# A change to a kernel

A Trainium2 kernel in raw Bass. Each change is traced through the code before it is run; then its result is given, and at the end why.

## The inputs

From the reference program:

~~~python
kernel_name = 'mk_flamingo_gated_d1_seqx_r4_15c073'
~~~

The reference program's inputs, by name, type and shape:

~~~text
x: float32 [4, 1024, 256]
ctx_1024: float32 [4, 77, 256]
fside_1xSxS2_0: float32 [1, 1024, 77]
g_xattn: float32 [1]
g_ffn: float32 [1]
L0_xattn_W1: float32 [256, 256]
L0_xattn_b1: float32 [256]
L0_xattn_W2: float32 [256, 256]
L0_xattn_b2: float32 [256]
L0_ffn_router_w: float32 [256, 8]
L0_ffn_router_b: float32 [8]
L0_ffn_w1: float32 [8, 256, 2048]
L0_ffn_w2: float32 [8, 1024, 256]
~~~

## The kernel

This version passes the check below. Parts that the changes do not touch are left out, as marked.

~~~python
from contextlib import ExitStack
import concourse.bass as bass
from concourse import mybir
FP32 = mybir.dt.float32
FP32R = mybir.dt.float32r
I32 = mybir.dt.int32
FP16 = mybir.dt.float16
ALU = mybir.AluOpType
ACT = mybir.ActivationFunctionType
AX = mybir.AxisListType
P = 128
def flamingo_block(nc, x, ctx_kv, mask, g_xattn, g_ffn, w1, b1, w2, b2, router_w, router_b, e_w1, e_w2, out):
    B, S, D = x.shape
    KEYS = ctx_kv.shape[1]
    E, _, F2 = e_w1.shape
    F = F2 // 2
    DC = D // P
    NG = S // P
    N = B * S
    NT = N // P
    KB = B * KEYS
    EPS = 1e-5
    SCALE = float(D) ** -0.5
    XW = D + E
    ROW = XW + 2
    KW = KEYS + E
    MIN_TILES = 3
    PIECES = 3
    PW = F2
    EW = PIECES * PW
    MAXT = NT + MIN_TILES * (E - 1)
# ... lines 32 to 42 stand in the diff
    out_rows = out.rearrange("b s d -> (b s) d")
    rows = nc.dram_tensor("residual_rows", (N, ROW), FP32).ap()
    rows_gate = rows.rearrange("(b s p) c -> b p s c", b=B, p=P)[:, :, :, D:D + 1]
    rows_groups = rows.rearrange("(b s p) c -> s p b c", b=B, p=P)
    e_w1_pieces = e_w1.rearrange("e (k p) n -> (e k) p n", p=P)
    e_w2_pieces = e_w2.rearrange("e (c p) n -> e p c n", p=P)
    with ExitStack() as top:
        def buffers(stack, make):
            return lambda name, shape, dt=FP32: stack.enter_context(make(name, shape, dt))
        sb = buffers(top, nc.sbuf_tensor)
        def sem(name):
            return top.enter_context(nc.semaphore(name))
# ... lines 55 to 57 left out
        ident = sb("ident", [P, P])
        tanh_g = sb("tanh_g", [P, 2])
        idx_gather = sb("idx_gather", [P, COLS], I32)
        idx_scatter = sb("idx_scatter", [P, COLS], I32)
        tables = sb("tables", [4, P], I32)
        tile_expert, tile_first, tile_piece, last_sorted = (tables[r:r + 1, :] for r in range(4))
        part1 = ExitStack()
# ... lines 65 to 76 stand in the diff
        keys_t = sb1("keys_t", [P, DC, B, KW])
        values = sb1("values", [KEYS, B, XW])
        router_c = sb1("router_c", [P, DC, E])
        router_b_all = sb1("router_b_all", [P, E])
        bn1 = sb1("bn1", [P, NG, B, 6])
        mv1 = sb1("mv1", [P, NG, B, 2])
        rstd1 = sb1("rstd1", [P, NG, B])
        bn2 = sb1("bn2", [P, 2, B, 6])
        mv2 = sb1("mv2", [P, 2, B, 2])
        rstd2 = sb1("rstd2", [P, NG, B])
        var_eps1 = sb1("var_eps1", [P, NG, B])
        var_eps2 = sb1("var_eps2", [P, 2, B])
        minus_half = sb1("minus_half", [P, 3 * B])
        x_t = sb1("x_t", [P, 2, DC, B * P])
        masked = sb1("masked", [P, 2, B, KEYS])
        neg_max = sb1("neg_max", [P, 2, B])
        probs = sb1("probs", [P, 2, B, KEYS])
        prob_sum = sb1("prob_sum", [P, 2, B])
        prob_inv = sb1("prob_inv", [P, 2, B])
        probs_t = sb1("probs_t", [KEYS, 2, B * P])
# ... lines 97 to 116 stand in the diff
        b1_in = sb0("b1_in", [P, DC])
        b2_in = sb0("b2_in", [P, DC])
        bq = sb0("bq", [P, DC])
        bq_wide = sb0("bq_wide", [P, DC, P])
        router_in = sb0("router_in", [P, DC, E])
        mean_of = sb0("mean_of", [P, P])
        gates_in = sb0("gates_in", [P, 2])
        kp_t = sb0("kp_t", [P, DC, KB])
        prep.close()
        sbr = buffers(part1, nc.sbuf_tensor)
        onehot = sbr("onehot", [P, E, NT], FP16)
        work_a = sbr("work_a", [P, NT, E])
        work_b = sbr("work_b", [P, NT, E])
        work_e = sbr("work_e", [P, NT, E])
        best = sbr("best", [P, NT])
        first = sbr("first", [P, NT])
        gate = sbr("gate", [P, NT])
        cum = sbr("cum", [P, E * NT])
        counts_i = sbr("counts_i", [P, E], I32)
        tiles_i = sbr("tiles_i", [P, E], I32)
        tiles_f = sbr("tiles_f", [P, E])
# ... lines 138 to 144 stand in the diff
        tab_w = sbr("tab_w", [P, 2, E])
        tab_k = sbr("tab_k", [P, 3])
        tab = sbr("tab", [P, 4])
        ps_xt = [ps1(f"ps_xt{k}", [P, B * P]) for k in range(DC)]
        ps_s = [ps1(f"ps_s{k}", [P, 512]) for k in range(2)]
        ps_p = ps1("ps_p", [P, 512])
        ps_o = [ps1(f"ps_o{k}", [P, 512]) for k in range(3)]
        ps_l = ps_o[2]
        part1.close()
        part2 = ExitStack()
        sb2 = buffers(part2, nc.sbuf_tensor)
        ps2 = buffers(part2, nc.psum_tensor)
        idx_now = sb2("idx_now", [P, 2], I32)
        x_sorted = sb2("x_sorted", [P, ROW])
        x_norm = sb2("x_norm", [P, D])
# ... lines 160 to 166 left out
        out_tile = sb2("out_tile", [P, D])
# ... lines 168 to 170 left out
        py = ps2("py", [P, HALF])
        px = ps2("px", [P, HALF])
        part2.close()
        w2_loaded = sem("w2_loaded")
        w1_loaded = sem("w1_loaded")
        ctx_loaded = sem("ctx_loaded")
        b_loaded = sem("b_loaded")
        gates_loaded = sem("gates_loaded")
        router_loaded = sem("router_loaded")
# ... lines 180 to 186 stand in the diff
        w2t_psum = sem("w2t_psum")
        w2t_ready = sem("w2t_ready")
        ctxt_psum = sem("ctxt_psum")
        ctxt_ready = [sem(f"ctxt_ready{k}") for k in range(DC)]
        router_mean_psum = sem("router_mean_psum")
        router_c_ready = sem("router_c_ready")
        w1c_step = sem("w1c_step")
        m_psum = sem("m_psum")
        mc_psum = sem("mc_psum")
        mc_ready = sem("mc_ready")
        bq_step = sem("bq_step")
# ... lines 198 to 200 left out
        bias_psum = sem("bias_psum")
        keys_psum = sem("keys_psum")
        keys_ready = sem("keys_ready")
        values_ready = sem("values_ready")
        vr_psum = sem("vr_psum")
        vr_ready = sem("vr_ready")
# ... lines 207 to 211 left out
        bias_ready = sem("bias_ready")
# ... lines 213 to 228 left out
        bn2_ready = sem("bn2_ready")
        mv2_ready = sem("mv2_ready")
        route_step = sem("route_step")
        route_pool = sem("route_pool")
        centered = sem("centered")
        gate_exp = sem("gate_exp")
        onehot_ready = sem("onehot_ready")
# ... lines 236 to 243 stand in the diff
        lists_step = sem("lists_step")
        lists_ready = sem("lists_ready")
        tables_ready = sem("tables_ready")
        w_hi_ready = sem("w_hi_ready")
        w_ready = sem("w_ready")
        idx_now_ready = sem("idx_now_ready")
        gathered = sem("gathered")
# ... lines 251 to 254 left out
        xlo_ready = sem("xlo_ready")
        up_psum = [sem(f"up_psum{j}") for j in range(2)]
        silu_ready = [sem(f"silu_ready{j}") for j in range(2)]
        hidden_ready = [sem(f"hidden_ready{j}") for j in range(2)]
        ht_psum = [sem(f"ht_psum{j}") for j in range(2)]
        hhi_ready = [sem(f"hhi_ready{j}") for j in range(2)]
        hlo_ready = [sem(f"hlo_ready{j}") for j in range(2)]
# ... lines 262 to 269 stand in the diff
        block = top.enter_context(nc.Block())
        @block.sync
        def _(sp):
# ... lines 273 to 279 stand in the diff
                    sp.wait_ge(piece_loaded, 16 * k)
                at = staging[:, k * PW:(k + 1) * PW]
                if k < DC:
# ... lines 283 to 295 stand in the diff
                    sp.dma_start(rows_gate[b], gate[:].rearrange("p (s b o) -> p s b o", b=B, o=1)[:, :, b]).then_inc(gate_stored, 16)
            for p in range(PIECES, E * PIECES):
                e, k = divmod(p, PIECES)
                sp.wait_ge(w_ready, p + 1 - PIECES)
                sp.wait_ge(piece_loaded, 16 * p)
                at = staging[:, k * PW:(k + 1) * PW]
                if k < DC:
                    sp.dma_start(at, e_w1_pieces[e * DC + k]).then_inc(piece_loaded, 16)
                else:
                    sp.dma_start(at.rearrange("p (c n) -> p c n", n=D), e_w2_pieces[e]).then_inc(piece_loaded, 16)
        @block.gpsimd
        def _(pool):
            step = [0]
            def link(instruction):
                step[0] += 1
                instruction.then_inc(pool_step, 1)
                pool.wait_ge(pool_step, step[0])
            link(nc.gpsimd.memset(ident[:], 0.0))
            nc.gpsimd.affine_select(out=ident[:], in_=ident[:], compare_op=ALU.not_equal, fill=1.0, base=0,
                                    pattern=[[-1, P]], channel_multiplier=1).then_inc(consts_ready, 1)
            nc.gpsimd.memset(mean_of[:], 1.0 / D)
            nc.gpsimd.memset(minus_half[:], -0.5).then_inc(consts_ready, 1)
            nc.gpsimd.memset(restart[:], 1.0)
            link(nc.gpsimd.memset(not_before[:], 0.0))
            nc.gpsimd.memset(restart[:, :, 0], 0.0)
# ... lines 321 to 330 stand in the diff
                nc.gpsimd.iota(token_of[:, :, h * (B // 2):(h + 1) * (B // 2)], [[P, NG], [S, B // 2]],
                               base=h - (1 - h) * (N // 2), channel_multiplier=1,
                               allow_small_or_imprecise_dtypes=True).then_inc(consts_ready, 1)
            def norm1(first_group, end_group):
                n = (end_group - first_group) * B
                at = slice(first_group, end_group)
                pool.wait_ge(mv1_ready, end_group)
                link(nc.gpsimd.tensor_scalar(var_eps1[:, at], mv1[:, at, :, 1], EPS, None, ALU.add))
                nc.gpsimd.tensor_tensor(out=rstd1[:, at], in0=var_eps1[:, at],
                                        in1=minus_half[:, 0:n].rearrange("p (g b) -> p g b", b=B),
                                        op=ALU.pow).then_inc(rstd1_ready, end_group - first_group)
            def mask1(g):
                if g == 0:
                    pool.wait_ge(mask_loaded, 16)
                    pool.wait_ge(bias_ready, 1)
                if g >= 2:
                    pool.wait_ge(masked_ready, g - 1)
                nc.gpsimd.tensor_tensor(out=mask_c[:, g % 2], in0=bias_c[:].rearrange("p (b k) -> p b k", b=B),
                                        in1=mask_in[:, g:g + 1, :].to_broadcast([P, B, KEYS]),
                                        op=ALU.add).then_inc(mask_c_ready, 1)
            def norm2(g):
                r = g % 2
# ... lines 353 to 362 stand in the diff
                nc.gpsimd.tensor_tensor(out=logits[:, g * B:(g + 1) * B], in0=logit_tmp[:],
                                        in1=router_b_all[:].unsqueeze(1).to_broadcast([P, B, E]),
                                        op=ALU.add).then_inc(logits_ready, 1)
            def low0(c):
                pool.wait_ge(w_hi_ready, c + 1)
                at = slice(c * W_CHUNK, (c + 1) * W_CHUNK)
                lo = nc.gpsimd.tensor_tensor(out=w_lo[:, at], in0=staging[:, at], in1=w_hi[:, at].bitcast(FP32),
# ... lines 370 to 388 stand in the diff
            def last_row(t):
                return N - 1 if isinstance(t, int) else pool.snap((t >> 6) + (N - 1))
            pool.wait_ge(gate_stored, 16 * B)
            pool.wait_ge(lists_ready, 1)
            for t in range(3):
                if t:
# ... lines 395 to 442 left out
        def _(act):
# ... lines 444 to 452 left out
            nc.scalar.copy(ctx_t[:, 0], ps_s[0][:, 0:KB]).then_inc(ctxt_ready[0], 1)
            act.wait_ge(gates_loaded, 32)
            nc.scalar.activation(tanh_g[:], gates_in[:], ACT.Tanh).then_inc(tanh_ready, 1)
# ... lines 456 to 465 left out
            act.wait_ge(bq_step, 1)
            nc.scalar.activation(kp_t[:, 0], ps_o[0][:, 0:KB], ACT.Identity, bias=bq[:, 0:1]).then_inc(kp_ready[0], 1)
            copy_xt(0)
            act.wait_ge(keys_psum, 1)
            nc.scalar.mul(keys_t[:, 0, :, 0:KEYS], ps_p[:, 0:KB].rearrange("p (b k) -> p b k", b=B), SCALE
                          ).then_inc(keys_ready, 1)
            def high0(c):
                if c % 2 == 0:
                    act.wait_ge(piece_loaded, 16 * (c // 2 + 1))
                at = slice(c * W_CHUNK, (c + 1) * W_CHUNK)
                nc.scalar.copy(w_hi[:, at], staging[:, at]).then_inc(w_hi_ready, 1)
            def copy_pt(g):
# ... lines 478 to 480 left out
                nc.scalar.copy(probs_t[:, g % 2], ps_p[0:KEYS, :]).then_inc(pt_ready, 1)
            def softmax(g):
# ... lines 483 to 487 left out
                for b in range(B):
                    last = nc.scalar.activation(probs[:, r, b], masked[:, r, b], ACT.Exp, bias=neg_max[:, r, b:b + 1],
                                                accum_out=prob_sum[:, r, b:b + 1])
                last.then_inc(probs_ready, 1)
            for i in range(NG + 1):
                if i + 1 < NG:
                    copy_xt(i + 1)
                if 0 <= i - 1 < NG:
                    copy_pt(i - 1)
                if i < NG:
                    softmax(i)
                if i < N_CHUNK:
# ... lines 500 to 513 stand in the diff
            last_tile = act.value_load(last_sorted[:, 0:1], min_val=E * MIN_TILES - 1, max_val=MAXT - 1)
            total = act.snap(last_tile + 1)
            def x_high(t):
                act.wait_ge(xt_psum, t + 1)
                nc.scalar.copy(xt_hi[:], px[:, 0:D].rearrange("p (k n) -> p k n", k=DC)).then_inc(xhi_ready, 1)
            def residual_copy(t):
                act.wait_ge(gathered, t * 16 + 16)
# ... lines 521 to 534 left out
            def tile(t, start):
# ... lines 536 to 541 left out
                first = act.value_load(tile_first[:, bass.ds(t, 1)], min_val=0, max_val=MAXT)
                h_high(t, 0, start)
                with act.If(piece > 0):
                    slot = ((piece // PIECES) & 1) * EW
                    src = (piece % PIECES) * PW
                    act.wait_ge(down_psum[1], first + 1)
# ... lines 548 to 555 left out
        def _(dve):
            def stats1(g):
                dve.wait_ge(x_loaded[g], 16)
                for b in range(B):
                    last = nc.vector.bn_stats(bn1[:, g, b], x_all[:, g, b, 0:D])
                last.then_inc(bn1_ready, 1)
                dve.wait_ge(bn1_ready, g + 1)
                for b in range(B):
                    last = nc.vector.bn_aggr(mv1[:, g, b], bn1[:, g, b])
                last.then_inc(mv1_ready, 1)
            dve.wait_ge(w2t_psum, 1)
            nc.vector.tensor_copy(w2_t[:], ps_o[0][:].rearrange("p (c d) -> p c d", c=DC)).then_inc(w2t_ready, 1)
            dve.wait_ge(w1_loaded, 16)
            nc.vector.tensor_reduce(w1_mean[:, 0], w1_in[:], AX.X, ALU.add).then_inc(w1c_step, 1)
            dve.wait_ge(w1c_step, 1)
            nc.vector.tensor_scalar(w1_mean[:, 1], w1_mean[:, 0], 1.0 / D, None, ALU.mult).then_inc(w1c_step, 1)
            dve.wait_ge(w1c_step, 2)
            nc.vector.tensor_tensor(out=w1_c[:], in0=w1_in[:], in1=w1_mean[:, 1].unsqueeze(2).to_broadcast([P, DC, D]),
                                    op=ALU.subtract).then_inc(w1c_step, 1)
            dve.wait_ge(ctxt_psum, 1)
            nc.vector.tensor_copy(ctx_t[:, 1], ps_s[1][:, 0:KB]).then_inc(ctxt_ready[1], 1)
            dve.wait_ge(router_mean_psum, 1)
# ... lines 578 to 607 stand in the diff
                dve.wait_ge(scores_psum, g + 1)
                dve.wait_ge(mask_c_ready, g + 1)
                if g >= 2:
                    dve.wait_ge(probs_ready, g - 1)
                dve.wait_ge(rstd1_ready, g + 1)
                for b in range(B):
                    last = nc.vector.scalar_tensor_tensor(out=masked[:, r, b], in0=scored[:, b, 0:KEYS],
                                                          scalar=rstd1[:, g, b:b + 1], in1=mask_c[:, r, b],
                                                          op0=ALU.mult, op1=ALU.add)
                last.then_inc(masked_ready, 1)
                nc.vector.tensor_copy(x_all[:, g, :, D:XW], scored[:, :, KEYS:KW]).then_inc(x_logits_ready, 1)
                dve.wait_ge(masked_ready, g + 1)
                nc.vector.tensor_reduce(neg_max[:, r], masked[:, r], AX.X, ALU.max, negate=True).then_inc(max_ready, 1)
            def invert_sums(g):
                r = g % 2
                dve.wait_ge(probs_ready, g + 1)
                nc.vector.reciprocal(prob_inv[:, r], prob_sum[:, r]).then_inc(inv_ready, 1)
                dve.wait_ge(inv_ready, g + 1)
# ... lines 626 to 644 stand in the diff
                    dve.wait_ge(rstd2_ready, g - 1)
                for b in range(B):
                    last = nc.vector.bn_aggr(mv2[:, r, b], bn2[:, r, b])
                last.then_inc(mv2_ready, 1)
            for i in range(NG + 2):
                if i < NG:
                    mask_and_max(i)
                if 0 <= i - 2 < NG:
# ... lines 653 to 661 stand in the diff
                instruction.then_inc(route_step, 1)
                dve.wait_ge(route_step, step[0])
            def over_experts(v):
                return v.unsqueeze(2).to_broadcast([P, NT, E])
            def over_tiles(v):
                return v.unsqueeze(1).to_broadcast([P, NT, E])
            dve.wait_ge(logits_ready, NG)
            dve.wait_ge(consts_ready, 4)
            link(nc.vector.tensor_reduce(best[:], logits[:], AX.X, ALU.max))
            nc.vector.tensor_tensor(out=work_b[:], in0=logits[:], in1=over_experts(best[:]), op=ALU.subtract
                                    ).then_inc(centered, 1)
            dve.wait_ge(centered, 1)
# ... lines 674 to 681 stand in the diff
            nc.vector.tensor_scalar(gate[:], recip[:], tanh_g[:, 1:2], None, ALU.mult).then_inc(gate_ready, 1)
            nc.vector.memset(bounds[:, 0:1], 0.0)
            cum_et = cum[:].rearrange("p (e t) -> p e t", t=NT)
            wa = work_a[:].rearrange("p t e -> p (t e)")
            wa_et = wa.rearrange("p (e t) -> p e t", t=NT)
            dve.wait_ge(ranks_psum, 1)
            link(nc.vector.tensor_tensor_scan(cum[:], restart[:].rearrange("p e t -> p (e t)"), ps_xt[1][:, 0:E * NT],
                                              0.0, ALU.mult, ALU.add))
            link(nc.vector.tensor_scalar(counts_i[:], cum_et[:, :, NT - 1], float(P - 1), None, ALU.add))
            link(nc.vector.tensor_scalar(tiles_i[:], counts_i[:], 7, None, ALU.arith_shift_right))
            link(nc.vector.tensor_scalar(tiles_f[:], tiles_i[:], float(MIN_TILES), None, ALU.max))
            link(nc.vector.tensor_tensor_scan(bounds[:, 1:E + 1], restart[:, 0, 1:E + 1], tiles_f[:], 0.0, ALU.mult,
                                              ALU.add))
            nc.vector.tensor_scalar(shift[:], bounds[:, 0:E], float(P), None, ALU.mult)
            link(nc.vector.tensor_tensor(out=wa, in0=cum[:], in1=ps_xt[0][:, 0:E * NT], op=ALU.add))
            link(nc.vector.tensor_tensor(out=wa_et, in0=wa_et, in1=shift[:].unsqueeze(2).to_broadcast([P, E, NT]),
                                         op=ALU.add))
            link(nc.vector.tensor_tensor(out=wa_et, in0=wa_et, in1=onehot[:], op=ALU.mult))
            with nc.allow_low_precision(reason="one whole number and zeros"):
                link(nc.vector.tensor_reduce(pos_i[:, 0], wa_et.rearrange("p e t -> p t e"), AX.X, ALU.add))
            nc.vector.tensor_scalar(pos_i[:, 1], pos_i[:, 0], 7, None, ALU.arith_shift_right)
# ... lines 703 to 715 stand in the diff
                                           in1=past_hole[:], op0=ALU.add, op1=ALU.subtract).then_inc(lists_ready, 1)
            nc.vector.tensor_scalar(empty[:], ps_s[0][:, 0:COLS], 0.0, float(N), ALU.is_equal, ALU.mult
                                    ).then_inc(lists_ready, 1)
            dve.wait_ge(lists_ready, 2)
            nc.vector.tensor_tensor(out=idx_scatter[:], in0=idx_gather[:], in1=empty[:], op=ALU.add).then_inc(lists_ready, 1)
            link(nc.vector.tensor_scalar(tab_w[:, 0], bounds[:, 0:E], part_iota[:], None, ALU.is_le))
            link(nc.vector.tensor_tensor(out=tab_w[:, 1], in0=tab_w[:, 0], in1=bounds[:, 0:E], op=ALU.mult))
            nc.vector.tensor_reduce(tab_k[:, 0:1], tab_w[:, 0], AX.X, ALU.add)
            link(nc.vector.tensor_reduce(tab[:, 1:2], tab_w[:, 1], AX.X, ALU.max))
            link(nc.vector.tensor_tensor(out=tab_k[:, 1:2], in0=part_iota[:], in1=tab[:, 1:2], op=ALU.subtract))
            link(nc.vector.scalar_tensor_tensor(out=tab_k[:, 2:3], in0=tab_k[:, 0:1], scalar=float(PIECES),
                                                in1=tab_k[:, 1:2], op0=ALU.mult, op1=ALU.add))
            link(nc.vector.scalar_tensor_tensor(out=tab_k[:, 2:3], in0=tab_k[:, 1:2], scalar=float(PIECES),
                                                in1=tab_k[:, 2:3], op0=ALU.is_lt, op1=ALU.mult))
            nc.vector.tensor_scalar(tab[:, 0:1], tab_k[:, 0:1], -1.0, None, ALU.add)
            nc.vector.tensor_scalar(tab[:, 3:4], bounds[:, E:E + 1], -1.0, None, ALU.add)
            nc.vector.scalar_tensor_tensor(out=tab[:, 2:3], in0=tab_k[:, 2:3], scalar=float(E * PIECES),
                                           in1=tab_k[:, 2:3], op0=ALU.is_lt, op1=ALU.mult).then_inc(tab_ready, 1)
            def norm(t):
# ... lines 735 to 737 left out
                nc.vector.tensor_scalar(x_norm[:], x_sorted[:, 0:D], x_sorted[:, XW + 1:XW + 2], x_sorted[:, XW:XW + 1],
                                        ALU.mult, ALU.subtract).then_inc(xnorm_ready, 1)
            def x_low(t):
                dve.wait_ge(xhi_ready, t + 1)
                nc.vector.tensor_tensor(out=xt_lo[:], in0=px[:, 0:D].rearrange("p (k n) -> p k n", k=DC),
                                        in1=xt_hi[:].bitcast(FP32), op=ALU.subtract).then_inc(xlo_ready, 1)
            def multiply(t, j, start):
# ... lines 745 to 747 left out
                nc.vector.tensor_tensor(out=hidden[:, j], in0=pg[j][:], in1=silu[:, j], op=ALU.mult
# ... lines 749 to 753 left out
            def finish(t):
# ... lines 755 to 757 left out
                nc.vector.scalar_tensor_tensor(out=out_tile[:], in0=py[:, 0:D], scalar=residual[:, bass.ds((t & (RES - 1)) * RW + D, 1)],
                                               in1=residual[:, bass.ds((t & (RES - 1)) * RW, D)], op0=ALU.mult,
# ... lines 760 to 781 left out
        def _(pe):
            mm = nc.tensor.matmul
            def transpose_tokens(g):
                pe.wait_ge(x_loaded[g], 16)
                if g:
                    pe.wait_ge(xt1_ready, g)
                for k in range(DC):
                    for b in range(B):
                        last = nc.tensor.transpose(ps_xt[k][:, b * P:(b + 1) * P], x_all[:, g, b, k * P:(k + 1) * P],
                                                   ident[:])
                last.then_inc(xt1_psum, 1)
            pe.wait_ge(consts_ready, 1)
            pe.wait_ge(w2_loaded, 16)
            for k in range(DC):
                for oc in range(DC):
                    last = nc.tensor.transpose(ps_o[0][:, k * D + oc * P:k * D + (oc + 1) * P],
                                               w2_in[:, oc, k * P:(k + 1) * P], ident[:])
            last.then_inc(w2t_psum, 1)
            pe.wait_ge(ctx_loaded, 16)
            for dc in range(DC):
                for b in range(B):
                    last = nc.tensor.transpose(ps_s[dc][:, b * KEYS:(b + 1) * KEYS], ctx_in[:, b, dc * P:(dc + 1) * P],
                                               ident[0:KEYS, 0:KEYS])
            last.then_inc(ctxt_psum, 1)
            pe.wait_ge(router_loaded, 16)
            pe.wait_ge(consts_ready, 2)
            for k in range(DC):
                last = mm(ps_xt[0][:, 0:E], mean_of[:], router_in[:, k], start=k == 0, stop=k == DC - 1)
# ... lines 810 to 812 left out
            for dc in range(DC):
                for k in range(DC):
                    last = mm(ps_p[:, dc * D:(dc + 1) * D], w1_in[:, k, dc * P:(dc + 1) * P], w2_t[:, k], start=k == 0,
# ... lines 816 to 818 left out
            for oc in range(DC):
                for k in range(DC):
                    last = mm(ps_l[:, E + oc:E + oc + 1], w2_t[:, k, oc * P:(oc + 1) * P], b1_in[:, k:k + 1],
# ... lines 822 to 826 left out
            for oc in range(DC):
                for k in range(DC):
                    last = mm((ps_o[0], ps_s[0])[oc][:, 0:KB], m_t[:, k, oc * P:(oc + 1) * P], ctx_t[:, k], start=k == 0,
                              stop=k == DC - 1)
            last.then_inc(kp_psum, 1)
            pe.wait_ge(w1c_step, 3)
            for oc in range(DC):
                for k in range(DC):
                    last = mm(ps_o[1][:, oc * D:(oc + 1) * D], w2_t[:, k, oc * P:(oc + 1) * P], w1_c[:, k], start=k == 0,
                              stop=k == DC - 1)
# ... lines 837 to 848 stand in the diff
            for dc in range(DC):
                for k in range(DC):
                    last = mm((ps_p, ps_o[1])[dc][:, 0:KB], m_c[:, k, dc * P:(dc + 1) * P], kp_t[:, k], start=k == 0,
                              stop=k == DC - 1)
            last.then_inc(keys_psum, 1)
            pe.wait_ge(bq_step, 2)
            for k in range(DC):
                last = mm(ps_s[1][:, 0:KB], bq_wide[:, k], kp_t[:, k], start=k == 0, stop=k == DC - 1)
            last.then_inc(bias_psum, 1)
            def transpose_probs(g):
# ... lines 859 to 861 left out
                for b in range(B):
                    last = nc.tensor.transpose(ps_p[0:KEYS, b * P:(b + 1) * P], probs[:, g % 2, b], ident[:])
                last.then_inc(pt_psum, 1)
            def scores(g):
# ... lines 866 to 869 left out
                for b in range(B):
                    for k in range(DC):
                        last = mm(ps_s[g % 2][:, b * KW:(b + 1) * KW], x_t[:, g % 2, k, b * P:(b + 1) * P],
                                  keys_t[:, k, b], start=k == 0, stop=k == DC - 1)
                last.then_inc(scores_psum, 1)
            def attend(g):
                pe.wait_ge(pt_ready, g + 1)
                for b in range(B):
                    if B * g + b >= 3:
# ... lines 879 to 893 stand in the diff
                    attend(i - 2)
            pe.wait_ge(onehot_ready, 1)
            pe.wait_ge(consts_ready, 4)
            hot = onehot[:].rearrange("p e t -> p (e t)")
# ... lines 898 to 908 stand in the diff
            def transpose_x(t):
                pe.wait_ge(xnorm_ready, t + 1)
                for k in range(DC):
                    last = nc.tensor.transpose(px[:, k * P:(k + 1) * P], x_norm[:, k * P:(k + 1) * P], ident[:])
                last.then_inc(xt_psum, 1)
            def up(t, j, slot):
# ... lines 915 to 917 left out
                for k in range(DC):
                    for xt, ws in ((xt_hi, (w_hi, w_lo)), (xt_lo, (w_hi,))):
                        for w in ws:
                            for ps, col in ((pa[j], j * HALF), (pg[j], F + j * HALF)):
                                last = mm(ps[:], xt[:, k], w[:, bass.ds(slot + (k * PW + col), HALF)], start=n == 0,
# ... lines 923 to 932 left out
            def down(t, j, slot):
                n = 0
                for c in range(HC):
                    for ht, ws in ((ht_hi, (w_hi, w_lo)), (ht_lo, (w_hi,))):
                        for w in ws:
                            last = mm(py[:, 0:D], ht[:, j, c * P:(c + 1) * P],
                                      w[:, bass.ds(slot + (DC * PW + (j * HC + c) * D), D)],
# ... lines 940 to 999 left out
~~~

## The check

Each version is built for the chip and then run in the instruction-level simulator with its race detector on. The run must end, and the outputs must be finite and agree with the reference within bounds. A version can fail by a data race, a semaphore race, a deadlock, NaN or inf, wrong values, a read of memory that it has not written, or a refusal by the build. The simulator fills memory that was never written with NaN and refuses most reads of bytes that still belong to an earlier tile.

## Change 1, to the kernel above

~~~diff
--- before.py
+++ after.py
@@ -32,11 +32,10 @@
     COLS = MAXT + 2
     HALF = 512
     HC = HALF // P
-    HOT = 8
-    ACT_HOT = 8
+    HT = NT // 2
     RES = 4
     RW = D + 1
-    assert N <= 4096 and B % 2 == 0 and (NT - ACT_HOT) % HOT == 0
+    assert N <= 4096 and B % 2 == 0
     assert DC == 2 and F == 2 * HALF and (F // P) * D == PW and D * F2 == DC * P * PW
     x_groups = x.rearrange("b (s p) d -> s p b d", p=P)
     mask_groups = mask.rearrange("a (s p) k -> p (a s) k", p=P)
@@ -65,12 +64,13 @@
         sb1 = buffers(part1, nc.sbuf_tensor)
         ps1 = buffers(part1, nc.psum_tensor)
         x_stack = ExitStack()
-        x_all = buffers(x_stack, nc.sbuf_tensor)("x_all", [P, NG, B, XW])
+        x_all = buffers(x_stack, nc.sbuf_tensor)("x_all", [P, NG, B, ROW])
         x_stack.close()
-        slot_hot = sb1("slot_hot", [P, NT, P], FP16)
-        col_hot = sb1("col_hot", [P, NT, COLS], FP16)
-        sb1("x_rest", [P, NG * B * XW - NT * (P + COLS) // 2])
-        x_row = sb1("x_row", [P, 2, B, ROW])
+        slot_iota = sb1("slot_iota", [P, P, NT], FP16)
+        col_iota = sb1("col_iota", [P, COLS, NT], FP16)
+        slot_hot = sb1("slot_hot", [P, P, NT], FP16)
+        col_hot = sb1("col_hot", [P, COLS, NT], FP16)
+        sb1("x_rest", [P, NG * B * ROW - NT * (P + COLS)])
         mask_in = sb1("mask_in", [P, NG, KEYS])
         mask_c = sb1("mask_c", [P, 2, B, KEYS])
         bias_c = sb1("bias_c", [P, KB])
@@ -97,20 +97,15 @@
         logits = sb1("logits", [P, NT, E])
         not_before = sb1("not_before", [P, P], FP16)
         ones = sb1("ones", [P, P], FP16)
-        one_col = sb1("one_col", [P, 1])
         restart = sb1("restart", [P, E, NT], FP16)
-        slot_iota = sb1("slot_iota", [P, P], FP16)
-        col_iota = sb1("col_iota", [P, COLS], FP16)
         expert_m8 = sb1("expert_m8", [P, E])
-        token_v = sb1("token_v", [P, NT])
+        token_v = sb1("token_v", [P, NT], FP16)
         part_iota = sb1("part_iota", [P, 1])
         logit_tmp = sb1("logit_tmp", [P, B, E])
         prep = ExitStack()
         sb0 = buffers(prep, nc.sbuf_tensor)
         ctx_in = sb0("ctx_in", [KEYS, B, D])
-        rows_flat = x_row[:].rearrange("p r b c -> p (r b c)")
-        w1_in, w2_in, w1_c, w2_t = (rows_flat[:, k * DC * D:(k + 1) * DC * D].rearrange("p (c d) -> p c d", c=DC)
-                                    for k in range(4))
+        w1_in, w2_in, w1_c, w2_t = (sb0(name, [P, DC, D]) for name in ("w1_in", "w2_in", "w1_c", "w2_t"))
         w1_mean = sb0("w1_mean", [P, 2, DC])
         ctx_t = sb0("ctx_t", [P, DC, KB])
         m_t, m_c = (x_t[:, 1, k].rearrange("p (c d) -> p c d", c=DC) for k in range(2))
@@ -138,7 +133,7 @@
         bounds = sbr("bounds", [P, E + 1])
         shift = sbr("shift", [P, E])
         pos_i = sbr("pos_i", [P, 3, NT], I32)
-        pos_f = sbr("pos_f", [P, 2, NT])
+        pos_f = sbr("pos_f", [P, 2, NT], FP16)
         recip = sbr("recip", [P, NT])
         past_hole = sbr("past_hole", [P, COLS])
         empty = sbr("empty", [P, COLS])
@@ -180,7 +175,7 @@
         router_b_loaded = sem("router_b_loaded")
         mask_loaded = sem("mask_loaded")
         x_loaded = [sem(f"x_loaded{g}") for g in range(NG)]
-        rows_stored = [sem(f"rows_stored{i}") for i in range(2)]
+        rows_stored = sem("rows_stored")
         piece_loaded = sem("piece_loaded")
         consts_ready = sem("consts_ready")
         tanh_ready = sem("tanh_ready")
@@ -236,8 +231,7 @@
         ranks_psum = sem("ranks_psum")
         pos_ready = sem("pos_ready")
         gate_ready = sem("gate_ready")
-        act_distance = sem("act_distance")
-        act_slot_hot = sem("act_slot_hot")
+        iotas_ready = sem("iotas_ready")
         hot_ready = sem("hot_ready")
         logits_ready = sem("logits_ready")
         gate_stored = sem("gate_stored")
@@ -262,8 +256,8 @@
         down_psum = [sem(f"down_psum{j}") for j in range(2)]
         out_ready = sem("out_ready")
         scattered = sem("scattered")
-        NB = (NT - ACT_HOT) // HOT
         W_CHUNK = PW // 2
+        EARLY = 5
         QUARTERS = 4
         QW = PW // QUARTERS
         N_CHUNK = PIECES * PW // W_CHUNK
@@ -273,7 +267,7 @@
             sp.dma_start(w2_in[:], w2.rearrange("(c p) d -> p c d", p=P)).then_inc(w2_loaded, 16)
             sp.dma_start(ctx_in[:], ctx_kv.rearrange("b k d -> k b d")).then_inc(ctx_loaded, 16)
             sp.dma_start(w1_in[:], w1.rearrange("(c p) d -> p c d", p=P)).then_inc(w1_loaded, 16)
-            for g in range(4):
+            for g in range(NG):
                 sp.dma_start(x_all[:, g, :, 0:D], x_groups[g]).then_inc(x_loaded[g], 16)
             for k in range(PIECES):
                 if k:
@@ -283,13 +277,10 @@
                     sp.dma_start(at, e_w1_pieces[k]).then_inc(piece_loaded, 16)
                 else:
                     sp.dma_start(at.rearrange("p (c n) -> p c n", n=D), e_w2_pieces[0]).then_inc(piece_loaded, 16)
-                for g in range(4 + 2 * k, min(6 + 2 * k, NG)):
-                    sp.dma_start(x_all[:, g, :, 0:D], x_groups[g]).then_inc(x_loaded[g], 16)
             for g in range(NG):
                 sp.wait_ge(rstd2_ready, g + 1)
-                sp.dma_start(rows_groups[g], x_row[:, g % 2]).then_inc(rows_stored[g % 2], 16)
-            for i in range(2):
-                sp.wait_ge(rows_stored[i], 16 * (NG // 2))
+                sp.dma_start(rows_groups[g], x_all[:, g]).then_inc(rows_stored, 16)
+            sp.wait_ge(rows_stored, 16 * NG)
             sp.wait_ge(gate_ready, 1)
             with nc.allow_non_contiguous_dma(reason="one gate per row"):
                 for b in range(B):
@@ -321,10 +312,7 @@
             nc.gpsimd.affine_select(out=not_before[:], in_=not_before[:], compare_op=ALU.is_gt, fill=-1.0, base=0,
                                     pattern=[[1, P]], channel_multiplier=-1)
             nc.gpsimd.memset(ones[:], 1.0)
-            nc.gpsimd.memset(one_col[:], 1.0)
             nc.gpsimd.iota(part_iota[:], [[0, 1]], base=0, channel_multiplier=1, allow_small_or_imprecise_dtypes=True)
-            nc.gpsimd.iota(slot_iota[:], [[1, P]], base=0, channel_multiplier=0, allow_small_or_imprecise_dtypes=True)
-            nc.gpsimd.iota(col_iota[:], [[1, COLS]], base=0, channel_multiplier=0, allow_small_or_imprecise_dtypes=True)
             nc.gpsimd.iota(expert_m8[:], [[1, E]], base=-E, channel_multiplier=0, allow_small_or_imprecise_dtypes=True)
             token_of = token_v[:].rearrange("p (g b) -> p g b", b=B)
             for h in range(2):
@@ -353,10 +341,10 @@
                 pool.wait_ge(mv2_ready, g + 1)
                 link(nc.gpsimd.tensor_scalar(var_eps2[:, r], mv2[:, r, :, 1], EPS, None, ALU.add))
                 link(nc.gpsimd.tensor_tensor(out=rstd2[:, g], in0=var_eps2[:, r], in1=minus_half[:, 0:B], op=ALU.pow))
-                nc.gpsimd.tensor_copy(x_row[:, r, :, XW + 1], rstd2[:, g])
-                nc.gpsimd.tensor_tensor(out=x_row[:, r, :, XW], in0=mv2[:, r, :, 0], in1=rstd2[:, g],
+                nc.gpsimd.tensor_copy(x_all[:, g, :, XW + 1], rstd2[:, g])
+                nc.gpsimd.tensor_tensor(out=x_all[:, g, :, XW], in0=mv2[:, r, :, 0], in1=rstd2[:, g],
                                         op=ALU.mult).then_inc(rstd2_ready, 1)
-                link(nc.gpsimd.tensor_tensor(out=logit_tmp[:], in0=x_row[:, r, :, D:XW],
+                link(nc.gpsimd.tensor_tensor(out=logit_tmp[:], in0=x_all[:, g, :, D:XW],
                                              in1=rstd2[:, g].unsqueeze(2).to_broadcast([P, B, E]), op=ALU.mult))
                 if g == 0:
                     pool.wait_ge(router_b_loaded, 16)
@@ -370,19 +358,26 @@
                                              op=ALU.subtract)
                 if c % 2:
                     lo.then_inc(w_ready, 1)
-            norm1(0, 1)
-            norm1(1, 2)
+            for g in range(EARLY - 1):
+                norm1(g, g + 1)
             mask1(0)
             mask1(1)
+            norm1(EARLY - 1, EARLY)
             for i in range(NG + 2):
                 if 2 <= i + 1 < NG:
                     mask1(i + 1)
-                if 2 * i + 4 <= NG:
-                    norm1(2 * i + 2, 2 * i + 4)
+                if i < NG - EARLY:
+                    norm1(EARLY + i, EARLY + i + 1)
                 if 0 <= i - 2 < NG:
                     norm2(i - 2)
                 if 0 <= i - 1 < N_CHUNK:
                     low0(i - 1)
+                if i == NG - 1:
+                    pool.wait_ge(rows_stored, 16 * 3)
+                    nc.gpsimd.iota(slot_iota[:], [[1, P], [0, NT]], base=0, channel_multiplier=0,
+                                   allow_small_or_imprecise_dtypes=True)
+                    nc.gpsimd.iota(col_iota[:], [[1, COLS], [0, NT]], base=0, channel_multiplier=0,
+                                   allow_small_or_imprecise_dtypes=True).then_inc(iotas_ready, 1)
             def gather_rows(t, index):
                 pool.indirect_dma_start(x_sorted[:], None, rows, bass.IndirectOffsetOnAxis(ap=index, axis=0),
                                         bounds_check=last_row(t), oob_is_err=False).then_inc(gathered, 16)
@@ -500,14 +495,6 @@
                     high0(i)
             act.wait_ge(centered, 1)
             nc.scalar.activation(work_e[:], work_b[:], ACT.Exp).then_inc(gate_exp, 1)
-            act.wait_ge(pos_ready, 1)
-            act.wait_ge(consts_ready, 4)
-            for t in range(NT - ACT_HOT, NT):
-                last = nc.scalar.activation(slot_hot[:, t], slot_iota[:], ACT.Abs, bias=pos_f[:, 1, t:t + 1], scale=-1.0)
-            last.then_inc(act_distance, 1)
-            act.wait_ge(act_distance, 1)
-            batch = slot_hot[:, NT - ACT_HOT:NT]
-            nc.scalar.activation(batch, batch, ACT.Relu, bias=one_col[:], scale=-1.0).then_inc(act_slot_hot, 1)
             act.wait_ge(tab_psum, 1)
             nc.scalar.copy(tables[:], ps_p[0:4, 0:P]).then_inc(tables_ready, 1)
             act.wait_ge(tables_ready, 1)
@@ -578,30 +565,35 @@
             nc.vector.tensor_tensor(out=router_c[:], in0=router_in[:],
                                     in1=ps_xt[0][:, 0:E].unsqueeze(1).to_broadcast([P, DC, E]),
                                     op=ALU.subtract).then_inc(router_c_ready, 1)
+            dve.wait_ge(router_c_ready, 1)
+            nc.vector.tensor_copy(keys_t[:, :, :, KEYS:KW],
+                                  router_c[:].unsqueeze(2).to_broadcast([P, DC, B, E])).then_inc(keys_ready, 1)
             stats1(0)
+            stats1(1)
             dve.wait_ge(bq_psum, 1)
             nc.vector.tensor_tensor(out=bq[:], in0=ps_l[:, E:E + DC], in1=b2_in[:], op=ALU.add).then_inc(bq_step, 1)
             dve.wait_ge(bq_step, 1)
             nc.vector.tensor_copy(bq_wide[:], bq[:].unsqueeze(2).to_broadcast([P, DC, P])).then_inc(bq_step, 1)
+            stats1(2)
             dve.wait_ge(kp_psum, 1)
             nc.vector.tensor_scalar(kp_t[:, 1], ps_s[0][:, 0:KB], bq[:, 1:2], None, ALU.add).then_inc(kp_ready[1], 1)
-            dve.wait_ge(mc_psum, 1)
-            nc.vector.tensor_copy(m_c[:], ps_o[1][:].rearrange("p (c d) -> p c d", c=DC)).then_inc(mc_ready, 1)
-            stats1(1)
             dve.wait_ge(tanh_ready, 1)
             dve.wait_ge(ctx_loaded, 16)
             nc.vector.tensor_scalar(values[:, :, 0:D], ctx_in[:], tanh_g[0:KEYS, 0:1], None, ALU.mult
                                     ).then_inc(values_ready, 1)
-            nc.vector.tensor_copy(keys_t[:, :, :, KEYS:KW],
-                                  router_c[:].unsqueeze(2).to_broadcast([P, DC, B, E])).then_inc(keys_ready, 1)
-            dve.wait_ge(bias_psum, 1)
-            nc.vector.tensor_scalar(bias_c[:], ps_s[1][:, 0:KB], SCALE, None, ALU.mult).then_inc(bias_ready, 1)
+            dve.wait_ge(mc_psum, 1)
+            nc.vector.tensor_copy(m_c[:], ps_o[1][:].rearrange("p (c d) -> p c d", c=DC)).then_inc(mc_ready, 1)
+            stats1(3)
             dve.wait_ge(keys_psum, 1)
             nc.vector.tensor_scalar(keys_t[:, 1, :, 0:KEYS], ps_o[1][:, 0:KB].rearrange("p (b k) -> p b k", b=B), SCALE,
                                     None, ALU.mult).then_inc(keys_ready, 1)
-            dve.wait_ge(vr_psum, 1)
-            nc.vector.tensor_scalar(values[:, :, D:XW], ps_l[0:KEYS, 16:16 + B * E].rearrange("p (b e) -> p b e", b=B),
-                                    tanh_g[0:KEYS, 0:1], None, ALU.mult).then_inc(vr_ready, 1)
+            dve.wait_ge(bias_psum, 1)
+            nc.vector.tensor_scalar(bias_c[:], ps_s[1][:, 0:KB], SCALE, None, ALU.mult).then_inc(bias_ready, 1)
+            stats1(4)
+            def router_values():
+                dve.wait_ge(vr_psum, 1)
+                nc.vector.tensor_scalar(values[:, :, D:XW], ps_l[0:KEYS, 16:16 + B * E].rearrange("p (b e) -> p b e", b=B),
+                                        tanh_g[0:KEYS, 0:1], None, ALU.mult).then_inc(vr_ready, 1)
             def mask_and_max(g):
                 r = g % 2
                 scored = ps_s[r][:, 0:B * KW].rearrange("p (b k) -> p b k", b=B)
@@ -626,19 +618,16 @@
             def add_attention(g):
                 r = g % 2
                 dve.wait_ge(x_logits_ready, g + 1)
-                if g >= 2:
-                    dve.wait_ge(rows_stored[r], 16 * (g // 2))
-                    dve.wait_ge(logits_ready, g - 1)
                 for b in range(B):
                     dve.wait_ge(attn_psum, B * g + b + 1)
-                    nc.vector.scalar_tensor_tensor(out=x_row[:, r, b, 0:XW], in0=ps_o[(B * g + b) % 3][:, 0:XW],
-                                                   scalar=prob_inv[:, r, b:b + 1], in1=x_all[:, g, b],
+                    nc.vector.scalar_tensor_tensor(out=x_all[:, g, b, 0:XW], in0=ps_o[(B * g + b) % 3][:, 0:XW],
+                                                   scalar=prob_inv[:, r, b:b + 1], in1=x_all[:, g, b, 0:XW],
                                                    op0=ALU.mult, op1=ALU.add).then_inc(x1_ready, 1)
             def stats2(g):
                 r = g % 2
                 dve.wait_ge(x1_ready, B * (g + 1))
                 for b in range(B):
-                    last = nc.vector.bn_stats(bn2[:, r, b], x_row[:, r, b, 0:D])
+                    last = nc.vector.bn_stats(bn2[:, r, b], x_all[:, g, b, 0:D])
                 last.then_inc(bn2_ready, 1)
                 dve.wait_ge(bn2_ready, g + 1)
                 if g >= 2:
@@ -653,9 +642,10 @@
                     invert_sums(i - 2)
                     add_attention(i - 2)
                     stats2(i - 2)
-                if i < 3:
-                    stats1(2 * i + 2)
-                    stats1(2 * i + 3)
+                if i == 0:
+                    router_values()
+                if i < NG - EARLY:
+                    stats1(EARLY + i)
             step = [0]
             def link(instruction):
                 step[0] += 1
@@ -674,8 +664,9 @@
             link(nc.vector.scalar_tensor_tensor(out=work_a[:], in0=work_b[:], scalar=0.0, in1=over_tiles(expert_m8[:]),
                                                 op0=ALU.is_equal, op1=ALU.mult))
             link(nc.vector.tensor_reduce(first[:], work_a[:], AX.X, ALU.min))
-            nc.vector.tensor_tensor(out=onehot[:].rearrange("p e t -> p t e"), in0=over_tiles(expert_m8[:]),
-                                    in1=over_experts(first[:]), op=ALU.is_equal).then_inc(onehot_ready, 1)
+            nc.vector.tensor_tensor(out=onehot[:], in0=expert_m8[:].unsqueeze(2).to_broadcast([P, E, NT]),
+                                    in1=first[:].unsqueeze(1).to_broadcast([P, E, NT]),
+                                    op=ALU.is_equal).then_inc(onehot_ready, 1)
             dve.wait_ge(gate_exp, 1)
             link(nc.vector.tensor_reduce(best[:], work_e[:], AX.X, ALU.add))
             link(nc.vector.reciprocal(recip[:], best[:]))
@@ -703,13 +694,17 @@
             link(nc.vector.tensor_scalar(pos_i[:, 2], pos_i[:, 0], P - 1, None, ALU.bitwise_and))
             nc.vector.tensor_copy(pos_f[:], pos_i[:, 1:3]).then_inc(pos_ready, 1)
             dve.wait_ge(pos_ready, 1)
-            for t in range(NT):
-                if t < NT - ACT_HOT:
-                    nc.vector.tensor_scalar(slot_hot[:, t], slot_iota[:], pos_f[:, 1, t:t + 1], None, ALU.is_equal)
-                last = nc.vector.tensor_scalar(col_hot[:, t], col_iota[:], pos_f[:, 0, t:t + 1], token_v[:, t:t + 1],
-                                               ALU.is_equal, ALU.mult)
-                if t % HOT == HOT - 1:
-                    last.then_inc(hot_ready, 1)
+            dve.wait_ge(iotas_ready, 1)
+            for h in range(2):
+                at = slice(h * HT, (h + 1) * HT)
+                def of_token(v, n):
+                    return v[:, at].unsqueeze(1).to_broadcast([P, n, HT])
+                nc.vector.tensor_tensor(out=slot_hot[:, :, at], in0=slot_iota[:, :, at], in1=of_token(pos_f[:, 1], P),
+                                        op=ALU.is_equal)
+                link(nc.vector.tensor_tensor(out=col_hot[:, :, at], in0=col_iota[:, :, at],
+                                             in1=of_token(pos_f[:, 0], COLS), op=ALU.is_equal))
+                nc.vector.tensor_tensor(out=col_hot[:, :, at], in0=col_hot[:, :, at], in1=of_token(token_v, COLS),
+                                        op=ALU.mult).then_inc(hot_ready, 1)
             dve.wait_ge(lists_step, 1)
             link(nc.vector.tensor_scalar(past_hole[:], ps_s[0][:, 0:COLS], 0.0, None, ALU.is_gt))
             nc.vector.scalar_tensor_tensor(out=idx_gather[:], in0=ps_s[0][:, 0:COLS], scalar=float(N // 2),
@@ -837,12 +832,6 @@
             last.then_inc(mc_psum, 1)
             pe.wait_ge(router_c_ready, 1)
             transpose_tokens(0)
-            pe.wait_ge(bq_step, 1)
-            for b in range(B):
-                for k in range(DC):
-                    last = mm(ps_l[0:KEYS, 16 + b * E:16 + (b + 1) * E], ctx_t[:, k, b * KEYS:(b + 1) * KEYS],
-                              router_c[:, k], start=k == 0, stop=k == DC - 1)
-            last.then_inc(vr_psum, 1)
             for k in range(DC):
                 pe.wait_ge(kp_ready[k], 1)
             pe.wait_ge(mc_ready, 1)
@@ -879,15 +868,25 @@
                         pe.wait_ge(x1_ready, B * g + b - 2)
                     mm(ps_o[(B * g + b) % 3][:, 0:XW], probs_t[:, g % 2, b * P:(b + 1) * P], values[:, b], start=True,
                        stop=True).then_inc(attn_psum, 1)
+            def router_by_keys():
+                for b in range(B):
+                    for k in range(DC):
+                        last = mm(ps_l[0:KEYS, 16 + b * E:16 + (b + 1) * E], ctx_t[:, k, b * KEYS:(b + 1) * KEYS],
+                                  router_c[:, k], start=k == 0, stop=k == DC - 1)
+                last.then_inc(vr_psum, 1)
             pe.wait_ge(keys_ready, 3)
-            pe.wait_ge(bias_ready, 1)
-            pe.wait_ge(values_ready, 1)
-            pe.wait_ge(vr_ready, 1)
             for i in range(NG + 2):
+                if i == 1:
+                    pe.wait_ge(bias_ready, 1)
                 if i < NG:
                     scores(i)
                 if i + 1 < NG:
                     transpose_tokens(i + 1)
+                if i == 0:
+                    router_by_keys()
+                if i == 2:
+                    pe.wait_ge(values_ready, 1)
+                    pe.wait_ge(vr_ready, 1)
                 if 0 <= i - 1 < NG:
                     transpose_probs(i - 1)
                 if 0 <= i - 2 < NG:
@@ -898,11 +897,9 @@
             mm(ps_xt[1][:, 0:E * NT], ones[:], hot, start=True, stop=True)
             mm(ps_xt[0][:, 0:E * NT], not_before[:], hot, start=True, stop=True).then_inc(ranks_psum, 1)
             for t in range(NT):
-                if t % HOT == 0:
-                    pe.wait_ge(hot_ready, t // HOT + 1)
-                if t == NT - ACT_HOT:
-                    pe.wait_ge(act_slot_hot, 1)
-                last = mm(ps_s[0][:, 0:COLS], slot_hot[:, t], col_hot[:, t], start=t == 0, stop=t == NT - 1)
+                if t % HT == 0:
+                    pe.wait_ge(hot_ready, t // HT + 1)
+                last = mm(ps_s[0][:, 0:COLS], slot_hot[:, :, t], col_hot[:, :, t], start=t == 0, stop=t == NT - 1)
             last.then_inc(lists_step, 1)
             pe.wait_ge(tab_ready, 1)
             nc.tensor.transpose(ps_p[0:4, 0:P], tab[:], ident[:]).then_inc(tab_psum, 1)
~~~

### Trace

1. The hunks, in order.
- Constants: `HOT`, `ACT_HOT` and `NB` go; `HT = NT // 2` and `EARLY = 5` come.
- SBUF: `x_all` widens to `ROW`. `slot_iota`, `col_iota`, `slot_hot` and `col_hot` (token last) are laid over it, then `x_rest`. `x_row` and `one_col` go; `w1_in`, `w2_in`, `w1_c`, `w2_t` become `prep` buffers; `token_v` and `pos_f` become FP16.
- Semaphores: the two `rows_stored` become one; `iotas_ready` replaces the two ACT semaphores.
- SP: all x loads come first; the row stores read `x_all[:, g]`.
- Pool: iotas move to `i == NG - 1` behind `wait_ge(rows_stored, 16 * 3)`; `norm1` is rescheduled; `norm2` writes `x_all`.
- ACT: the hot block is removed.
- DVE: prologue reordered, `router_values` added, attention added in place, `onehot` rewritten, hot matrices built in two halves.
- PE: `router_by_keys` moved into the loop; waits moved; hot operands become strided.

2. Sizes. The old `stats1` calls cover groups 0..7, so NG = 8. `B * P` in one bank and `B % 2 == 0`, with N <= 4096, fit B = 4, NT = 32. E = 8 fits the name `expert_m8`, giving XW = 264, ROW = 266, MAXT = 53, COLS = 55. One group of `x_all` takes 4*266*4 = 4256 bytes per partition, 34048 in all. Overlay: `slot_iota` 0..8192, `col_iota` 8192..11712, `slot_hot` 11712..19904, `col_hot` 19904..23424, then `x_rest` 2656*4 = 10624, ending at 34048. The overlay exactly fills `x_all`. `x_row` gave back 8512 bytes; the four weight buffers take 8192 in `prep` and `x_all` grows by 256, so space does not grow.

3. Are the FP16 values exact? `token_v` has base -2048 for the lower half and 1 for the upper, so it spans -2048..-1 and 1..2048, all exact in FP16. `pos_f` holds a column below 55 and a slot below 128. Products are one token or zero. The numbers hold.

4. DVE prologue against PE. The `keys_t` router part now waits `router_c_ready` 1. The three increments of `keys_ready` are still three, and PE waits for all of them. The `ps_l` write in `router_by_keys` follows PE's `wait_ge(bq_step, 2)`, so the `bq` read is over. `router_values` waits `vr_psum`, and PE waits `vr_ready` at i = 2 before `attend(0)` can reach `ps_o[2]`. `ps_s[1]` is protected at i = 1 by `bias_ready`. Those bank reuses are closed by those waits.

5. Deadlock around the norms? Pool runs `norm1` 0..3, needing `mv1_ready` 4; DVE reaches `stats1(3)` without Pool's norms. `mask1(0)` needs `bias_ready`, also free of Pool's norms. `norm1(4)` needs `stats1(4)`, issued before the DVE loop. At i = 0 Pool waits for `mv1_ready` 6; DVE does `mask_and_max(0)`, `router_values`, `stats1(5)`, and its needs (`mask_c_ready` 1, `rstd1_ready` 1, `vr_psum`) are met. At i = 2 Pool waits for `mv1_ready` 8 before `norm2(0)`; DVE does `add_attention(0)` and `stats2(0)`, neither waiting for `norm2(0)`, then `stats1(7)`. The loop advances; the last trip at i = 9 contains only `norm2(7)` work.

6. In-place attention. `x_all[:, g, b, 0:XW]` is both addend and output, element for element. PE's transpose of group g precedes its scores and `attn_psum`; the logits columns are guarded by `x_logits_ready` g+1. The DMA of group g waits `rstd2_ready` g+1, which follows `mv2_ready` and x1. Pool's later read of columns D:XW meets only the DMA's read. This part is ordered.

7. Next, the stores: `sp.dma_start(rows_groups[g], x_all[:, g]).then_inc(rows_stored, 16)` for g = 0..7. Between them SP waits only `rstd2_ready` g+1, never an earlier store. Pool at i = 7 has run `norm2(5)` before the wait, so `rstd2_ready` is 6 and SP may have issued stores 0..5, up to 96 increments in all. Which of them can meet `wait_ge(rows_stored, 16 * 3)`? The Trainium skill's DMA page states that completion is not FIFO per issuing engine and that two DMAs in flight on one semaphore can fill each other's count. For instance stores 1, 2 and 3 can give 48 while store 0 is still reading. By contrast, `piece_loaded` is kept exact by SP waiting `16 * k` before each next piece, and each `x_loaded` is its own semaphore. The old `rows_stored[g % 2]` had its next same-parity store gated through DVE's wait. Nothing gates stores 0..5 of the new one. The wait does not identify stores 0, 1 and 2.

8. What rests on that wait? `slot_iota` and `col_iota` write bytes 0..11712, which are groups 0, 1 and part of 2 (8512..12768). Three stores would be the right set if the count named them, but it does not; a store may still read group 0 under the iota.

9. Does DVE's write of `slot_hot` have its own guard? It covers 11712..19904, groups 2, 3 and 4; `col_hot` reaches group 5 (21280..25536). DVE waits `logits_ready` 8, `gate_exp`, `ranks_psum`, `pos_ready` and `iotas_ready`. `logits_ready` comes from Pool's `norm2`, which does not wait for stores. `iotas_ready` carries at most 48 of `rows_stored`. Stores 3, 4 and 5 are therefore not ordered before the DVE write on any reading of the count. The only full wait, `sp.wait_ge(rows_stored, 16 * NG)`, leads to `gate_stored`, which the printed DVE lines before the hot loop do not wait for. That is a data race as well, later in the program.

10. Remaining places. `onehot` now writes in [e, t] order from broadcasts of `expert_m8` and `first`, the same equality. `of_token(pos_f[:, 1], P)` slices [P, NT] to 32/2 = 16 tokens and broadcasts over P, shape [P, P, 16], matching `slot_iota[:, :, at]`. The `link` orders the `col_hot` equality before its product. PE reads `slot_hot[:, :, t]` with a 64-byte step, legal though slow, and waits `hot_ready` 1 at t = 0 and 2 at t = 16. The increment sits on the last DVE write of each half. `w1_in` and its companions are loaded before their readers; the later `sbr` overlay is written after the attention chain has passed PE's last reads.

11. Weighing. The arithmetic, space and progress hold. Two ordering faults remain: the intermediate count 48 on a semaphore shared by several ungated stores, met at Pool trip 7, and the unguarded `slot_hot` and `col_hot` writes over groups still being stored, met later on DVE. The first is expected to be reported as a semaphore race; should same-queue increments be taken as ordered, the data race would be next.

Verdict before the run: it fails with a semaphore race (chance of passing: 5 in 100).

### Result

The version failed with a semaphore race.

~~~text
SemaphoreRace: Pool (I-296) waits for semaphore $116 rows_stored >= 48, which can be met by SP (I-69) (incremented it to 16), SP (I-71) (incremented it to 32), SP (I-73) (incremented it to 48) and also by SP (I-75) (incremented it to 64), SP (I-77) (incremented it to 80), SP (I-79) (incremented it to 96): on hardware the wait may pass after either.
~~~

## Trying a fix

Step 7 found it: Pool's wait for `rows_stored` >= 48 can be met by increments to 64, 80 and 96 from ungated stores. Step 9's unguarded `slot_hot` and `col_hot` writes need ordering too. Splitting the semaphore per three stores lets Pool and DVE name theirs without serializing SP.

~~~diff
--- before.py
+++ after.py
@@ -176,5 +176,5 @@
         mask_loaded = sem("mask_loaded")
         x_loaded = [sem(f"x_loaded{g}") for g in range(NG)]
-        rows_stored = sem("rows_stored")
+        rows_stored = [sem(f"rows_stored{i}") for i in range((NG + 2) // 3)]
         piece_loaded = sem("piece_loaded")
         consts_ready = sem("consts_ready")
@@ -280,6 +280,7 @@
             for g in range(NG):
                 sp.wait_ge(rstd2_ready, g + 1)
-                sp.dma_start(rows_groups[g], x_all[:, g]).then_inc(rows_stored, 16)
-            sp.wait_ge(rows_stored, 16 * NG)
+                sp.dma_start(rows_groups[g], x_all[:, g]).then_inc(rows_stored[g // 3], 16)
+            for i in range((NG + 2) // 3):
+                sp.wait_ge(rows_stored[i], 16 * min(3, NG - 3 * i))
             sp.wait_ge(gate_ready, 1)
             with nc.allow_non_contiguous_dma(reason="one gate per row"):
@@ -374,5 +375,5 @@
                     low0(i - 1)
                 if i == NG - 1:
-                    pool.wait_ge(rows_stored, 16 * 3)
+                    pool.wait_ge(rows_stored[0], 16 * 3)
                     nc.gpsimd.iota(slot_iota[:], [[1, P], [0, NT]], base=0, channel_multiplier=0,
                                    allow_small_or_imprecise_dtypes=True)
@@ -696,4 +697,5 @@
             dve.wait_ge(pos_ready, 1)
             dve.wait_ge(iotas_ready, 1)
+            dve.wait_ge(rows_stored[1], 16 * 3)
             for h in range(2):
                 at = slice(h * HT, (h + 1) * HT)
~~~

Each wait now counts every increment its semaphore receives: 48, 48 and 32. Pool's iotas end at byte 11712, inside group 2; DVE's hot matrices end at 23424, inside group 5, and `iotas_ready` carries stores 0 to 2. SP can issue stores 3 to 5 without DVE's hot block, so no cycle arises. Two more semaphores are needed. The remaining risk is a fault in left-out lines or the shifted layout that the first error hid. Chance of passing: 86 in 100.

The patched version passed the check.

The run confirms that the check passes with the stores' increments split 48, 48 and 32 over three semaphores; the patched version was not run on a chip. The patch cures the fault: every wait on `rows_stored` counts all increments of its semaphore, and SP still issues stores 0 to 5 without waiting for earlier ones. The DVE wait for `rows_stored[1]` holds its hot writes until stores 3 to 5 land. No run tested that hunk alone.

## Why change 1 failed

The message shows a case of the rule on the Trainium skill's DMA page: completion is not FIFO per issuing engine, so a partial count on a semaphore shared by stores in flight together names no store. An increment that a `wait_ge` did not count is safe when ordered after the wait or after the increments counted.

A chip can be harmed: the wait may pass while one of stores 0 to 2 still reads `x_all`, and the iotas overwrite those bytes. A store's packets are spread over up to 16 DMA engines, each of which adds one to the count, and nothing is ordered across engines. Eight engines that have finished all six stores give 48 while the other eight may still be reading for store 0. Wrong rows on a chip were not run.

Before the change there was one semaphore per parity, with DVE waiting before reuse of `x_row`, and the hot matrices lay over `x_all`, which the stores did not read.

The trace in hindsight. Step 7 decided it, and its conclusion holds: 48 does not identify stores 0, 1 and 2. Its example is wrong for stores spread alike over the same rings: all 48 increments of stores 1, 2 and 3 would then include every engine, and within one ring a later packet's write comes after an earlier packet's read, so store 0 would have finished reading. The early count comes instead from some engines running ahead of others. The result settles the doubt left in step 11: issue on one queue does not order the increments for the checker. Step 9's second fault, DVE writing `slot_hot` and `col_hot` over groups 2 to 5 while stores may read them, is not in the message. The patched version waits for `rows_stored[1]` there, and reaches stores 0 to 2 through `iotas_ready`, so it lacks that fault; the race itself was not run. B = 4, E = 8 and N = 4096 in step 2 are inferred, and the byte ranges of steps 2, 8 and 9 rest on them. The claim on the `sbr` overlay that ends step 10 rests partly on left-out lines.

To carry over. When a change makes several ungated DMAs share one semaphore and waits for a partial count so as to reuse their source buffer, count every DMA that may be in flight at the wait. Check too that each engine writing over that buffer waits, itself or through another engine, for all the stores that read those bytes.
